# A change to a kernel

A Trainium2 kernel in Tile for eight cores. Each change is traced through the code before it is run; then its result is given, and at the end why.

## The inputs

From the reference program:

~~~python
kernel_name = 'mk_adj_resnorm_d4_adj_r2_82d9f9'
~~~

The reference program's inputs, by name, type and shape, before any split over the cores:

~~~text
x: bfloat16 [4096, 64]
adj: bfloat16 [4096, 4096]
L0_gnn_weight: bfloat16 [64, 64]
L0_gnn_bias: bfloat16 [64]
L1_gnn_W1: bfloat16 [64, 64]
L1_gnn_wih1: bfloat16 [192, 64]
L1_gnn_whh1: bfloat16 [192, 64]
L1_gnn_bih1: bfloat16 [192]
L1_gnn_bhh1: bfloat16 [192]
L1_gnn_W2: bfloat16 [64, 64]
L1_gnn_wih2: bfloat16 [192, 64]
L1_gnn_whh2: bfloat16 [192, 64]
L1_gnn_bih2: bfloat16 [192]
L1_gnn_bhh2: bfloat16 [192]
L2_gnn_W: bfloat16 [64, 64]
L3_gnn_W: bfloat16 [64, 128]
~~~

## The kernel

This version passes the check below. Lines that stand in the diff are not repeated here, as marked.

~~~python
# ... lines 1 to 3 stand in the diff
from concourse import mybir
DT = mybir.dt
# ... lines 6 to 14 stand in the diff
def input_shard_spec():
    return {"adj": (("core_a", "core_b", "hbm"), None)}
def kernel(tc, ins, outs):
    nc = tc.nc
# ... lines 19 to 383 stand in the diff
~~~

## The check

Each version is built for the chip and then run in the instruction-level simulator with its race detector on. The run must end, and the outputs must be finite and agree with the reference within bounds. A version can fail by a data race, a semaphore race, a deadlock, NaN or inf, wrong values, a read of memory that it has not written, or a refusal by the build. The simulator fills memory that was never written with NaN and refuses most reads of bytes that still belong to an earlier tile. Tile gives a tile its slot at its first write; tiles of one tag take their slots in the order in which the code first writes them, while other ready work may be reordered; a deadlock over slots is found when the kernel is built. The race detector takes semaphore waits and drains, with what follows from them, as order. Queue order serves between TensorE's matmuls and transposes, except in the row-tile case below; on another engine it does not order a compute instruction's write after an earlier compute instruction's read, whatever the distance. It also counts as data races, when nothing orders them, two engines on one PSUM bank and 32-partition quadrant, reads included; two matmuls from different row tiles of one tiling mode into one bank and quadrant; and two Pool instructions in which different Q7 cores both read or both write the same 16 partitions, the cores being counted from each operand's start partition. A wait on an engine's compute instruction covers its earlier compute instructions. Most reads of SBUF or PSUM bytes last written under another tensor's name are refused, padding included.

## Change 1, to the kernel above

~~~diff
--- before.py
+++ after.py
@@ -1,3 +1,4 @@
+import ml_dtypes
 import numpy as np
 import concourse.bass as bass
 import concourse.tile as tile
@@ -6,9 +7,7 @@
 ALU = mybir.AluOpType
 AF = mybir.ActivationFunctionType
 AX = mybir.AxisListType
-N = 4096
-D = 64
-R = 8
+ET = mybir.EngineType
 NB = 8
 CUT = 100.0
 EPS = 1e-5
@@ -19,365 +18,461 @@
     bf, f32, i16 = DT.bfloat16, DT.float32, DT.int16
     x, adj = ins["x"], ins["adj"]
     out = outs[0]
+    pe = nc.tensor
     eye = np.eye(128, dtype=np.float32)
     tri = np.zeros((128, 128), dtype=np.float32)
     for p in range(128):
         tri[p, :p] = -128.0
     cen = np.kron(np.eye(2), np.eye(64) - 1.0 / 64.0).astype(np.float32)
-    consts_np = np.concatenate([eye, tri, np.full((128, 128), -128.0, np.float32), cen, -128.0 * eye], axis=1)
+    consts_np = np.concatenate(
+        [eye, tri, np.full((128, 128), -128.0, np.float32), -128.0 * eye, cen], axis=1
+    ).astype(ml_dtypes.bfloat16)
     consts_d = nc.inline_tensor(consts_np, name="consts_np")
-    with tc.sbuf_pool(name="big", bufs=1) as big, tc.sbuf_pool(name="work", bufs=2) as work:
+    with (
+        tc.sbuf_pool(name="big", bufs=1) as big,
+        tc.sbuf_pool(name="l0", bufs=3) as l0,
+        tc.sbuf_pool(name="lw", bufs=2) as lw,
+        tc.psum_pool(name="ps", bufs=1) as psp,
+    ):
+        banks = [psp.tile([128, 512], f32, name=f"bank{i}") for i in range(8)]
         consts = big.tile([128, 640], bf, name="consts")
-        nc.gpsimd.dma_start(out=consts[:], in_=consts_d[:])
+        nc.scalar.dma_start(out=consts[:], in_=consts_d[:])
         ident = consts[:, 0:128]
         triw = consts[:, 128:256]
         onesw = consts[:, 256:384]
-        cenw = consts[:, 384:512]
-        m128 = consts[:, 512:640]
+        m128 = consts[:, 384:512]
+        cenw = consts[:, 512:640]
         xall = big.tile([128, NB, 256], bf, name="xall")
         adjr = [big.tile([128, 4, 512], bf, name=f"adjr{a}") for a in range(NB)]
         adjv = adj[:, :].rearrange("(p q) c -> p q c", q=4)
+        sync_order = tc.manual_schedule(engines={ET.SP})
+        sync_order.__enter__()
         for a in reversed(range(NB)):
             nc.sync.dma_start(out=adjr[a][:], in_=adjv[:, :, 512 * a : 512 * a + 512])
-        nc.scalar.dma_start(out=xall[:], in_=x[:, :].rearrange("(a p t) f -> p a (t f)", a=NB, p=128))
+            if a == NB - 2:
+                nc.sync.dma_start(out=xall[:], in_=x[:, :].rearrange("(a p t) f -> p a (t f)", a=NB, p=128))
         xown = big.tile([128, 4, 64], bf, name="xown")
         pid = nc.gpsimd.partition_id()
         nc.gpsimd.dma_start(
             out=xown[:], in_=x[bass.ds(pid * 512, 512), :].rearrange("(p t) f -> p t f", t=4)
         )
-        ones_row = big.tile([2, 256], bf, name="ones_row")
-        nc.vector.memset(ones_row[:], 1.0)
+        zt = big.tile([128, 512], bf, name="zt")
+        nc.vector.memset(zt[:], 0.0)
         ones64 = big.tile([128, 64], bf, name="ones64")
         nc.vector.memset(ones64[:], 1.0)
+        ones2 = big.tile([2, 128], bf, name="ones2")
+        nc.vector.memset(ones2[:], 1.0)
         epst = big.tile([128, 1], f32, name="epst")
         nc.vector.memset(epst[:], EPS)
-        gath = [big.tile([128, NB, 256], bf, name=f"gath{k}") for k in range(5)]
+        gath = [[big.tile([128, NB, 128], bf, name=f"gath{k}{c}") for c in range(2)] for k in range(5)]
         adjT = [big.tile([128, 4, 512], bf, name=f"adjT{a}") for a in range(NB)]
-        def bd_tile(name):
-            t = big.tile([128, 128], bf, name=name)
+        def bd_load(name, n, src):
+            t = big.tile([128, n, 128], bf, name=name)
             nc.gpsimd.memset(t[:], 0.0)
-            return t
-        def bd_fill(t, src, bias=None):
             for h in range(2):
                 s = slice(64 * h, 64 * h + 64)
-                if bias is None:
-                    nc.vector.tensor_copy(t[s, s], src[s, :])
+                nc.sync.dma_start(out=t[s, :, s], in_=src)
+            return t
+        one = lambda w: w[:, :].unsqueeze(1)
+        w0 = bd_load("w0", 1, one(ins["L0_gnn_weight"]))
+        b0 = big.tile([128, 1], bf, name="b0")
+        for h in range(2):
+            nc.sync.dma_start(
+                out=b0[64 * h : 64 * h + 64, :], in_=ins["L0_gnn_bias"][:].rearrange("(f o) -> f o", o=1)
+            )
+        gru_in = []
+        for k in (1, 2):
+            wd = bd_load(f"W{k}", 1, one(ins[f"L1_gnn_W{k}"]))
+            wih = bd_load(f"wih{k}", 3, ins[f"L1_gnn_wih{k}"][:, :].rearrange("(g o) f -> o g f", g=3))
+            whh = bd_load(f"whh{k}", 3, ins[f"L1_gnn_whh{k}"][:, :].rearrange("(g o) f -> o g f", g=3))
+            bt = big.tile([2, 4, 2, 64], bf, name=f"bt{k}")
+            nc.gpsimd.memset(bt[:], 0.0)
+            bi = ins[f"L1_gnn_bih{k}"][:].rearrange("(o g f) -> o g f", o=1, g=3)
+            bh = ins[f"L1_gnn_bhh{k}"][:].rearrange("(o g f) -> o g f", o=1, g=3)
+            for h in range(2):
+                nc.sync.dma_start(out=bt[0:1, 0:3, h, :], in_=bi)
+                nc.sync.dma_start(out=bt[1:2, 0:2, h, :], in_=bh[:, 0:2, :])
+                nc.sync.dma_start(out=bt[1:2, 3, h, :], in_=bh[:, 2, :])
+            gru_in.append((wd, wih, whh, bt))
+        w2 = bd_load("w2", 1, one(ins["L2_gnn_W"]))
+        w3 = bd_load("w3", 2, ins["L3_gnn_W"][:, :].rearrange("o (s f) -> o s f", s=2))
+        sync_order.__exit__(None, None, None)
+        def bview(i, n):
+            return banks[i][:].bitcast(bf)[:, 0:n]
+        def mm(o, lhsT, rhs, start, stop):
+            pe.matmul(o, lhsT=lhsT, rhs=rhs, start=start, stop=stop, skip_group_check=True)
+        w02T = big.tile([128, 256], bf, name="w02T")
+        w02c = big.tile([128, 256], bf, name="w02c")
+        w0c, w2c = w02c[:, 0:128], w02c[:, 128:256]
+        w3c = big.tile([128, 2, 128], bf, name="w3c")
+        gru = []
+        prep = []
+        def prep_a():
+            ps = bview(6, 256)
+            pe.transpose(ps[:, 0:128], w0[:, 0, :], ident)
+            pe.transpose(ps[:, 128:256], w2[:, 0, :], ident)
+            nc.vector.tensor_copy(w02T[:], ps)
+        def prep_b():
+            ps = banks[7][:, 0:256]
+            mm(ps[:, 0:128], w02T[:, 0:128], cenw, True, True)
+            mm(ps[:, 128:256], w02T[:, 128:256], cenw, True, True)
+            nc.vector.tensor_copy(w02c[:], ps)
+        def prep_c():
+            ps = banks[6][:, 0:256]
+            mm(ps[:, 0:128], w3[:, 0, :], cenw, True, True)
+            mm(ps[:, 128:256], w3[:, 1, :], cenw, True, True)
+            nc.vector.tensor_tensor(w3c[:, 0, :], ps[:, 0:128], cenw, op=ALU.add)
+            nc.vector.tensor_copy(w3c[:, 1, :], ps[:, 128:256])
+        prep += [prep_a, prep_b, prep_c]
+        for k in range(2):
+            wd, wih, whh, bt = gru_in[k]
+            wihT = big.tile([128, 384], bf, name=f"wihT{k}")
+            wh = big.tile([128, 3, 128], bf, name=f"wh{k}")
+            WT = big.tile([128, 128], bf, name=f"WT{k}")
+            wi = big.tile([128, 3, 128], bf, name=f"wi{k}")
+            gru.append((wi, wh, bt))
+            def p1(wih=wih, wihT=wihT):
+                ps = bview(7, 384)
+                for g in range(3):
+                    pe.transpose(ps[:, 128 * g : 128 * g + 128], wih[:, g, :], ident)
+                nc.vector.tensor_copy(wihT[:], ps)
+            def p2(whh=whh, wh=wh):
+                ps = bview(6, 384)
+                for g in range(3):
+                    pe.transpose(ps[:, 128 * g : 128 * g + 128], whh[:, g, :], ident)
+                nc.scalar.copy(wh[:].rearrange("p g o -> p (g o)"), ps)
+            def p3(wd=wd, WT=WT):
+                ps = bview(7, 128)
+                pe.transpose(ps, wd[:, 0, :], ident)
+                nc.vector.tensor_copy(WT[:], ps)
+            def p4(WT=WT, wihT=wihT, wi=wi):
+                ps = banks[6][:, 0:384]
+                mm(ps, WT[:], wihT[:], True, True)
+                nc.scalar.copy(wi[:].rearrange("p g o -> p (g o)"), ps)
+            prep += [p1, p2, p3, p4]
+        vl0 = l0.tile([128, 512], bf, name="vl")
+        nc.gpsimd.memset(vl0[:], 0.0)
+        nc.gpsimd.memset(vl0[0:1, :], -CUT)
+        vl = {0: vl0}
+        M, S2, V, W, G = {}, {}, {}, {}, {}
+        agg0 = banks[5][:, 0:256]
+        def tr(k, t):
+            a = NB - 1 - k
+            i = (2 * k + t // 2) % 3
+            if t == 0:
+                M[k] = l0.tile([128, 4, 512], bf, name="m")
+                S2[k] = l0.tile([128, 2, 512], bf, name="s2")
+                V[k] = l0.tile([128, 512], bf, name="v")
+                W[k] = l0.tile([128, 4, 512], i16, name="w")
+            pt = bview(i, 1024).rearrange("p (t n) -> p t n", t=2)
+            for q in range(4):
+                o = 256 * (q % 2) + 128 * (q // 2)
+                pe.transpose(pt[:, t % 2, o : o + 128], adjr[a][:, q, t::4], ident)
+            if t % 2 == 1:
+                dst = adjT[a][:, t - 1 : t + 1, :]
+                if t == 3 and (k == 0 or k % 4 == 3):
+                    nc.vector.tensor_copy(dst, pt)
                 else:
-                    nc.vector.tensor_scalar(t[s, s], src[s, :], bias[s, :], None, op0=ALU.add)
-        def center_fill(t, src):
-            ssum = work.tile([128, 1], f32, name="ssum")
-            nc.vector.reduce_sum(ssum[:], src, axis=AX.X)
-            nmean = work.tile([128, 1], f32, name="nmean")
-            nc.vector.tensor_scalar(nmean[:], ssum[:], -1.0 / 64.0, None, op0=ALU.mult)
-            bd_fill(t, src, nmean)
-        wq = nc.gpsimd
-        with tc.psum_pool(name="wps", bufs=1) as wps:
-            w0 = big.tile([128, 64], bf, name="w0")
+                    nc.scalar.copy(dst, pt)
+        def mask(k, tp):
+            a = NB - 1 - k
+            m = M[k]
+            nc.vector.tensor_scalar(
+                m[:, 2 * tp : 2 * tp + 2, :], adjT[a][:, 2 * tp : 2 * tp + 2, :], 0.0, None, op0=ALU.not_equal
+            )
+            nc.vector.tensor_tensor(S2[k][:, tp, :], m[:, 2 * tp, :], m[:, 2 * tp + 1, :], op=ALU.add)
+            if tp == 1:
+                eng = nc.vector if k == 0 else nc.gpsimd
+                eng.tensor_tensor(V[k][:], S2[k][:, 0, :], S2[k][:, 1, :], op=ALU.add)
+                if k < NB - 1:
+                    vl[k + 1] = l0.tile([128, 512], bf, name="vl")
+                    nc.gpsimd.tensor_tensor(vl[k + 1][:], vl[k][:], V[k][:], op=ALU.add)
+        def chain(k, s):
+            t = 3 - s
+            ch = banks[3 + k % 2][:]
+            if s == 0:
+                mm(ch, onesw, vl[k][:], True, False)
+                mm(ch, triw, V[k][:], False, True)
+            else:
+                mm(ch, m128, M[k][:, t + 1, :], False, True)
+            if t != 0:
+                G[k, t] = l0.tile([128, 512], i16, name="g")
+                nc.scalar.activation(G[k, t][:], ch, AF.Relu)
+            else:
+                nc.vector.scalar_tensor_tensor(W[k][:, t, :], ch, 0.0, M[k][:, t, :], op0=ALU.max, op1=ALU.mult)
+        def gate(k, s):
+            t = 3 - s
+            if t != 0:
+                nc.vector.tensor_tensor(
+                    W[k][:, t, :].bitcast(bf), G[k, t][:].bitcast(bf), M[k][:, t, :], op=ALU.mult
+                )
+        def agg(k, s):
+            t, a = 3 - s, NB - 1 - k
             for h in range(2):
-                wq.dma_start(out=w0[64 * h : 64 * h + 64, :], in_=ins["L0_gnn_weight"][:, :])
-            w0c = bd_tile("w0c")
-            center_fill(w0c, w0[:])
-            b0 = big.tile([1, 2, 64], bf, name="b0")
-            for h in range(2):
-                wq.dma_start(out=b0[:, h, :], in_=ins["L0_gnn_bias"][:].unsqueeze(0))
-            b0s = work.tile([1, 1], f32, name="b0s")
-            nc.vector.reduce_sum(b0s[:], b0[:, 0, :], axis=AX.X)
-            b0m = work.tile([1, 1], f32, name="b0m")
-            nc.vector.tensor_scalar(b0m[:], b0s[:], -1.0 / 64.0, None, op0=ALU.mult)
-            b0c = big.tile([1, 128], bf, name="b0c")
-            nc.vector.tensor_scalar(b0c[:], b0[:].rearrange("o h f -> o (h f)"), b0m[:], None, op0=ALU.add)
-            gru = []
-            for k in (1, 2):
-                Wd = big.tile([128, 64], bf, name=f"Wd{k}")
+                mm(
+                    agg0[64 * h : 64 * h + 64, :], xall[:, a, 64 * t : 64 * t + 64],
+                    W[k][:, t, 256 * h : 256 * h + 256].bitcast(bf),
+                    k == 0 and s == 0, k == NB - 1 and s == 3,
+                )
+        order = {ET.PE, ET.Activation, ET.DVE}
+        with tc.manual_schedule(engines=order):
+            for _ in range(5):
+                mm(banks[7][:], zt[:, 0:128], zt[:], True, True)
+            for t in range(4):
+                tr(0, t)
+            mask(0, 0)
+            mask(0, 1)
+            for t in range(4):
+                tr(1, t)
+            steps = {}
+            for k in range(NB):
+                for s in range(4):
+                    steps[4 * k + (k % 2) + 2 * s] = (k, s)
+            for u in range(39):
+                if u - 2 in steps:
+                    agg(*steps[u - 2])
+                if u in steps:
+                    chain(*steps[u])
+                if u - 1 in steps:
+                    gate(*steps[u - 1])
+                kk, t = u // 4 + 2, u % 4
+                if kk < NB:
+                    tr(kk, t)
+                if t == 0 and kk - 1 < NB:
+                    mask(kk - 1, 1)
+                if t == 3 and kk < NB:
+                    mask(kk, 0)
+                if u >= 26 and prep:
+                    prep.pop(0)()
+            while prep:
+                prep.pop(0)()
+        PN, TF, GT, AG = (4, 6), (4, 6), (2, 3), (0, 1)
+        DPS = 7
+        cs = [slice(0, 128), slice(128, 256)]
+        with (
+            tc.collective(
+                replica_groups=[list(range(8))], shared_outs=[g[:] for gg in gath for g in gg], sems=10
+            ) as cc,
+            tc.manual_schedule(engines={ET.PE}),
+        ):
+            pairs = [(a, t) for a in range(NB) for t in range(4)]
+            left = list(pairs)
+            def fill(n):
+                for _ in range(n):
+                    if left:
+                        a, t = left.pop(0)
+                        for h in range(2):
+                            mm(
+                                banks[DPS][64 * h : 64 * h + 64, 0:256], ones64[:],
+                                adjT[a][:, t, 256 * h : 256 * h + 256], (a, t) == (0, 0), not left,
+                            )
+                    else:
+                        mm(banks[5][:, 0:256], zt[:, 0:128], zt[:, 0:256], True, True)
+            def pn(c):
+                return banks[PN[c]][:, 0:128]
+            def tf(c, i=0):
+                return banks[TF[c]][:].bitcast(bf)[:, 512 + 128 * i : 640 + 128 * i]
+            def gt(c, i):
+                return banks[GT[c]][:, 128 * i : 128 * i + 128]
+            def ag(c):
+                return banks[AG[c]][:, 0:128]
+            def to_feat(node, c, dst, i=0, eng=None):
+                pe.transpose(tf(c, i), node, ident)
+                nc.scalar.copy(dst, tf(c, i))
+            def layer_norm(c, outs_):
+                ss = lw.tile([128, 2], f32, name=f"ss{c}")
                 for h in range(2):
-                    wq.dma_start(out=Wd[64 * h : 64 * h + 64, :], in_=ins[f"L1_gnn_W{k}"][:, :])
-                wT = {}
-                for nm in ("wih", "whh"):
-                    wd = big.tile([64, 3, 2, 64], bf, name=f"{nm}d{k}")
-                    for h in range(2):
-                        wq.dma_start(
-                            out=wd[:, :, h, :],
-                            in_=ins[f"L1_gnn_{nm}{k}"][:, :].rearrange("(g o) f -> o g f", g=3),
-                        )
-                    ps = wps.tile([128, 3, 64], bf, name="wtp")
-                    for g in range(3):
-                        nc.tensor.transpose(
-                            ps[:, g, :], wd[:, g, :, :].rearrange("o h f -> o (h f)"), ident[0:64, 0:64]
-                        )
-                    sb = big.tile([128, 3, 64], bf, name=f"{nm}T{k}")
-                    nc.vector.tensor_copy(sb[:], ps[:])
-                    wT[nm] = sb
-                psw = wps.tile([64, 128], bf, name="wwp")
-                nc.tensor.transpose(psw[:], Wd[:], ident)
-                WT = big.tile([64, 128], bf, name=f"WT{k}")
-                nc.vector.tensor_copy(WT[:], psw[:])
-                psc = wps.tile([128, 192], f32, name="wcp")
-                nc.tensor.matmul(
-                    psc[:], lhsT=WT[:], rhs=wT["wih"][0:64, :, :].rearrange("k g o -> k (g o)"), start=True, stop=True
-                )
-                wi, wh = [], []
-                for g in range(3):
-                    t = bd_tile(f"wi{k}{g}")
-                    bd_fill(t, psc[:, 64 * g : 64 * g + 64])
-                    wi.append(t)
-                    t = bd_tile(f"wh{k}{g}")
-                    bd_fill(t, wT["whh"][:, g, :])
-                    wh.append(t)
-                brz = big.tile([2, 2, 2, 64], bf, name=f"brz{k}")
-                bin_ = big.tile([1, 2, 64], bf, name=f"bin{k}")
-                bhn = big.tile([1, 2, 64], bf, name=f"bhn{k}")
-                bi, bh = ins[f"L1_gnn_bih{k}"], ins[f"L1_gnn_bhh{k}"]
-                for h in range(2):
-                    wq.dma_start(out=brz[0:1, :, h, :], in_=bi[0:128].rearrange("(o g f) -> o g f", o=1, g=2))
-                    wq.dma_start(out=brz[1:2, :, h, :], in_=bh[0:128].rearrange("(o g f) -> o g f", o=1, g=2))
-                    wq.dma_start(out=bin_[:, h, :], in_=bi[128:192].unsqueeze(0))
-                    wq.dma_start(out=bhn[:, h, :], in_=bh[128:192].unsqueeze(0))
-                gru.append((wi, wh, brz, bin_, bhn))
-            w2 = big.tile([128, 64], bf, name="w2")
-            for h in range(2):
-                wq.dma_start(out=w2[64 * h : 64 * h + 64, :], in_=ins["L2_gnn_W"][:, :])
-            w2c = bd_tile("w2c")
-            center_fill(w2c, w2[:])
-            w3 = big.tile([64, 2, 2, 64], bf, name="w3")
-            for h in range(2):
-                wq.dma_start(out=w3[:, :, h, :], in_=ins["L3_gnn_W"][:, :].rearrange("o (s f) -> o s f", s=2))
-            w3c = []
-            for s in range(2):
-                ps = wps.tile([128, 64], bf, name="w3p")
-                nc.tensor.transpose(ps[:], w3[:, s, :, :].rearrange("o h f -> o (h f)"), ident[0:64, 0:64])
-                t = bd_tile(f"w3c{s}")
-                center_fill(t, ps[:])
-                w3c.append(t)
-        with (
-            tc.psum_pool(name="ptp", bufs=2) as ptp,
-            tc.psum_pool(name="pch", bufs=3) as pch,
-            tc.psum_pool(name="pag", bufs=1) as pag,
-            tc.sbuf_pool(name="l0", bufs=3) as l0,
-        ):
-            vl = l0.tile([128, 512], bf, name="vl")
-            nc.vector.memset(vl[:], 0.0)
-            nc.vector.memset(vl[0:1, :], -CUT)
-            agg0 = pag.tile([128, 256], f32, name="agg0")
-            for a in reversed(range(NB)):
-                for tp in range(2):
-                    pt = ptp.tile([128, 2, 512], bf, name="pt")
-                    for t in range(2):
-                        for q in range(4):
-                            nc.tensor.transpose(
-                                pt[:, t, 256 * (q % 2) + 128 * (q // 2) : 256 * (q % 2) + 128 * (q // 2) + 128], adjr[a][:, q, 2 * tp + t :: 4], ident
-                            )
-                    if tp == 0:
-                        nc.scalar.copy(adjT[a][:, 0:2, :], pt[:])
-                    else:
-                        nc.vector.tensor_copy(adjT[a][:, 2:4, :], pt[:])
-                m = l0.tile([128, 4, 512], bf, name="m")
-                nc.vector.tensor_scalar(m[:], adjT[a][:], 0.0, None, op0=ALU.not_equal)
-                s2 = l0.tile([128, 2, 512], bf, name="s2")
-                nc.vector.tensor_tensor(s2[:], m[:, 0:2, :], m[:, 2:4, :], op=ALU.add)
-                v = l0.tile([128, 512], bf, name="v")
-                nc.vector.tensor_tensor(v[:], s2[:, 0, :], s2[:, 1, :], op=ALU.add)
-                ch = pch.tile([128, 512], f32, name="ch")
-                nc.tensor.matmul(ch[:], lhsT=triw, rhs=v[:], start=True, stop=False, skip_group_check=True)
-                nc.tensor.matmul(ch[:], lhsT=onesw, rhs=vl[:], start=False, stop=True, skip_group_check=True)
-                if a > 0:
-                    vl2 = l0.tile([128, 512], bf, name="vl")
-                    nc.vector.tensor_tensor(vl2[:], vl[:], v[:], op=ALU.add)
-                    vl = vl2
-                w = l0.tile([128, 4, 512], i16, name="w")
-                for t in reversed(range(4)):
-                    if t < 3:
-                        nc.tensor.matmul(
-                            ch[:], lhsT=m128, rhs=m[:, t + 1, :], start=False, stop=True, skip_group_check=True
-                        )
-                    if t % 2 == 1:
-                        g = l0.tile([128, 512], i16, name="g")
-                        nc.scalar.activation(g[:], ch[:], AF.Relu)
-                        nc.vector.tensor_tensor(
-                            w[:, t, :].bitcast(bf), g[:].bitcast(bf), m[:, t, :], op=ALU.mult
-                        )
-                    else:
-                        nc.vector.scalar_tensor_tensor(
-                            w[:, t, :], ch[:], 0.0, m[:, t, :], op0=ALU.max, op1=ALU.mult
-                        )
-                    for h in range(2):
-                        nc.tensor.matmul(
-                            agg0[64 * h : 64 * h + 64, :],
-                            lhsT=xall[:, a, 64 * t : 64 * t + 64],
-                            rhs=w[:, t, 256 * h : 256 * h + 256].bitcast(bf),
-                            start=(a == NB - 1 and t == 3),
-                            stop=(a == 0 and t == 0),
-                            skip_group_check=True,
-                        )
-            agg0s = big.tile([128, 256], bf, name="agg0s")
-            nc.scalar.mul(agg0s[:], agg0[:], float(2.0 ** (127 - CUT)))
-        def permT(t):
-            return t.rearrange("p (c h) f -> p c h f", c=2)
-        with (
-            tc.psum_pool(name="pb", bufs=1) as pb,
-            tc.sbuf_pool(name="lw", bufs=2) as lw,
-            tc.collective(replica_groups=[list(range(8))], shared_outs=[g[:] for g in gath], sems=5) as cc,
-        ):
-            def to_feat(node, name):
-                ps = pb.tile([128, 2, 128], bf, name="tf")
-                for c in range(2):
-                    nc.tensor.transpose(ps[:, c, :], node[:, 2 * c : 2 * c + 2, :].rearrange("p h f -> p (h f)"), ident)
-                sb = big.tile([128, 256], bf, name=name)
-                nc.vector.tensor_copy(sb[:], ps[:].rearrange("k c p -> k (c p)"))
-                return sb
-            def node_mm(ps, terms, rank1=None):
-                for c in range(2):
-                    n = len(terms) + (rank1 is not None)
-                    for i, (ft, wt) in enumerate(terms):
-                        nc.tensor.matmul(
-                            ps[:, c, :], lhsT=ft[:, 128 * c : 128 * c + 128], rhs=wt,
-                            start=(i == 0), stop=(i == n - 1), skip_group_check=True,
-                        )
-                    if rank1 is not None:
-                        nc.tensor.matmul(
-                            ps[:, c, :], lhsT=ones_row[0:1, 0:128], rhs=rank1, start=False, stop=True,
-                            skip_group_check=True,
-                        )
-            def layer_norm(ps, name, extra=None):
-                sq = lw.tile([128, 256], bf, name="sq")
-                nc.scalar.activation(sq[:], ps[:].rearrange("p c k -> p (c k)"), AF.Square)
-                ss = lw.tile([128, 4], f32, name="ss")
-                nc.vector.reduce_sum(ss[:], sq[:].rearrange("p (g f) -> p g f", f=64), axis=AX.X)
-                sd = lw.tile([128, 4], f32, name="sd")
+                    sq = lw.tile([128, 64], bf, name=f"sq{c}{h}")
+                    v = pn(c)[:, 64 * h : 64 * h + 64]
+                    nc.scalar.activation(sq[:], v, AF.Square, accum_out=ss[:, h : h + 1])
+                sd = lw.tile([128, 2], f32, name=f"sd{c}")
                 nc.scalar.activation(sd[:], ss[:], AF.Sqrt, bias=epst[:], scale=1.0 / 64.0)
-                rs = lw.tile([128, 4], f32, name="rs")
+                rs = lw.tile([128, 2], f32, name=f"rs{c}")
                 nc.vector.reciprocal(rs[:], sd[:])
-                res = []
-                psv = ps[:].rearrange("p c (h f) -> p c h f", h=2)
-                for nm, ex in ((name, None),) + (((name + "s", extra),) if extra is not None else ()):
+                pv = pn(c).rearrange("p (h f) -> p h f", h=2)
+                for o, ex in outs_:
                     sc = rs
                     if ex is not None:
-                        sc = lw.tile([128, 4], f32, name="rse")
+                        sc = lw.tile([128, 2], f32, name=f"rse{c}")
                         nc.vector.tensor_tensor(sc[:], rs[:], ex, op=ALU.mult)
-                    o = big.tile([128, 4, 64], bf, name=nm)
-                    scb = sc[:].rearrange("p (c h) -> p c h", c=2).unsqueeze(3).to_broadcast([128, 2, 2, 64])
-                    nc.vector.tensor_tensor(permT(o[:]), psv, scb, op=ALU.mult)
-                    res.append(o)
-                return res
-            def exchange(k, payload):
+                    nc.vector.tensor_tensor(
+                        o.rearrange("p (h f) -> p h f", h=2), pv,
+                        sc[:].unsqueeze(2).to_broadcast([128, 2, 64]), op=ALU.mult,
+                    )
+            def send(k, c, payload):
                 cc.remote_dma_broadcast_einops(
-                    gath[k][:], payload[:].rearrange("p t f -> p (t f)"), remote_sem=cc.sems[k],
-                    repeat="R p f -> S p R f",
+                    gath[k][c][:], payload, remote_sem=cc.sems[2 * k + c], repeat="R p f -> S p R f"
                 )
-                cc.wait_inc(cc.sems[k], 16, acquire=[gath[k][:]])
-            def spmm(lhs, name="agg", post=None):
-                ps = pb.tile([128, 256], f32, name="agg")
+            def recv(k):
+                for c in range(2):
+                    cc.wait_inc(cc.sems[2 * k + c], 16, acquire=[gath[k][c][:]])
+            def spmm(k, p, c, start, stop):
                 for a in range(NB):
-                    for t in range(4):
+                    for t in range(2):
                         for h in range(2):
-                            nc.tensor.matmul(
-                                ps[64 * h : 64 * h + 64, :], lhsT=lhs(a, t),
-                                rhs=adjT[a][:, t, 256 * h : 256 * h + 256],
-                                start=(a == 0 and t == 0),
-                                stop=(a == NB - 1 and t == 3 and post is None),
-                                skip_group_check=True,
+                            mm(
+                                ag(c)[64 * h : 64 * h + 64, :], gath[k][p][:, a, 64 * t : 64 * t + 64],
+                                adjT[a][:, 2 * p + t, 256 * h + 128 * c : 256 * h + 128 * c + 128],
+                                start and (a, t) == (0, 0), stop and (a, t) == (NB - 1, 1),
                             )
-                if post is not None:
-                    nc.tensor.matmul(ps[:], lhsT=ident, rhs=post, start=False, stop=True, skip_group_check=True)
-                return ps
-            xoT = to_feat(xown, "xoT")
-            pn = pb.tile([128, 2, 128], f32, name="pn")
-            node_mm(pn, [(xoT, cenw), (agg0s, w0c[:])], rank1=b0c[:])
-            (x1,) = layer_norm(pn, "x1")
-            exchange(0, x1)
-            x1T = to_feat(x1, "x1T")
-            dps = spmm(lambda a, t: ones64[:])
-            deg = big.tile([128, 256], f32, name="deg")
-            nc.vector.tensor_scalar(deg[:], dps[:], 1.0, None, op0=ALU.add)
-            rdeg = big.tile([128, 256], f32, name="rdeg")
-            nc.vector.reciprocal(rdeg[:], deg[:])
-            dcl = big.tile([128, 256], f32, name="dcl")
-            nc.vector.tensor_scalar(dcl[:], rdeg[:], 0.0, 1e35, op0=ALU.max, op1=ALU.min)
-            dsq = big.tile([128, 256], f32, name="dsq")
-            nc.scalar.activation(dsq[:], dcl[:], AF.Sqrt)
-            dinv = big.tile([128, 256], f32, name="dinv")
-            nc.vector.scalar_tensor_tensor(dinv[:], deg[:], 0.0, dsq[:], op0=ALU.is_gt, op1=ALU.mult)
-            dinvb = big.tile([128, 256], bf, name="dinvb")
-            nc.vector.tensor_copy(dinvb[:], dinv[:])
-            dnp = pb.tile([128, 2, 128], bf, name="tf")
-            for c in range(2):
-                nc.tensor.transpose(dnp[:, c, :], dinvb[:, 128 * c : 128 * c + 128], ident)
-            dnode = big.tile([128, 4], f32, name="dnode")
-            nc.vector.tensor_copy(
-                dnode[:].rearrange("p (c h) -> p c h", c=2),
-                dnp[:].rearrange("p c (h f) -> p c h f", h=2)[:, :, :, 0],
-            )
-            def gru_layer(k, g, hT):
-                wi, wh, brz, bin_, bhn = gru[k]
-                pr = pb.tile([128, 256], f32, name="pr")
-                pz = pb.tile([128, 256], f32, name="pz")
-                pi = pb.tile([128, 256], f32, name="pi")
-                ph = pb.tile([128, 256], f32, name="ph")
-                fl = lambda t: t.rearrange("o h f -> o (h f)")
-                for i, ps in ((0, pr), (1, pz)):
-                    nc.tensor.matmul(ps[:], lhsT=fl(brz[:, i, :, :]), rhs=ones_row[:], start=True, stop=False, skip_group_check=True)
-                    nc.tensor.matmul(ps[:], lhsT=wh[i][:], rhs=hT[:], start=False, stop=False, skip_group_check=True)
-                nc.tensor.matmul(pi[:], lhsT=fl(bin_[:]), rhs=ones_row[0:1, :], start=True, stop=False, skip_group_check=True)
-                nc.tensor.matmul(ph[:], lhsT=fl(bhn[:]), rhs=ones_row[0:1, :], start=True, stop=False, skip_group_check=True)
-                nc.tensor.matmul(ph[:], lhsT=wh[2][:], rhs=hT[:], start=False, stop=True, skip_group_check=True)
-                hn = lw.tile([128, 256], f32, name="hn")
-                nc.vector.tensor_copy(hn[:], ph[:])
-                ag = spmm(lambda a, t: gath[g][:, a, 64 * t : 64 * t + 64])
-                ags = lw.tile([128, 256], bf, name="ags")
-                nc.vector.tensor_copy(ags[:], ag[:])
-                for i, ps in ((0, pr), (2, pi), (1, pz)):
-                    nc.tensor.matmul(ps[:], lhsT=wi[i][:], rhs=ags[:], start=False, stop=True, skip_group_check=True)
-                r = lw.tile([128, 256], f32, name="r")
-                nc.scalar.activation(r[:], pr[:], AF.Sigmoid)
-                z = lw.tile([128, 256], bf, name="z")
-                nc.scalar.activation(z[:], pz[:], AF.Sigmoid)
-                omz = lw.tile([128, 256], bf, name="omz")
-                nc.scalar.activation(omz[:], pz[:], AF.Sigmoid, scale=-1.0)
-                t1 = lw.tile([128, 256], f32, name="t1")
-                nc.vector.tensor_tensor(t1[:], r[:], hn[:], op=ALU.mult)
-                t2 = lw.tile([128, 256], f32, name="t2")
-                nc.vector.tensor_tensor(t2[:], t1[:], pi[:], op=ALU.add)
-                zx = lw.tile([128, 256], bf, name="zx")
-                nc.vector.tensor_tensor(zx[:], z[:], hT[:], op=ALU.mult)
-                n = lw.tile([128, 256], bf, name="n")
+            def node(name):
+                return big.tile([128, 2, 128], bf, name=name)
+            def feat(name):
+                return big.tile([128, 256], bf, name=name)
+            xoT = feat("xoT")
+            xown2 = xown[:].rearrange("p (c h) f -> p c (h f)", c=2)
+            for c in range(2):
+                pe.transpose(tf(c), xown2[:, c, :], ident)
+                nc.vector.tensor_scalar(xoT[:, cs[c]], tf(c), b0[:], None, op0=ALU.add)
+            agg0s = feat("agg0s")
+            for c in range(2):
+                (nc.scalar.mul if c else nc.vector.tensor_scalar_mul)(
+                    agg0s[:, cs[c]], agg0[:, cs[c]], float(2.0 ** (127 - CUT))
+                )
+            x1, x1T = node("x1"), feat("x1T")
+            for c in range(2):
+                mm(pn(c), xoT[:, cs[c]], cenw, True, False)
+                mm(pn(c), agg0s[:, cs[c]], w0c, False, True)
+            for c in range(2):
+                layer_norm(c, [(x1[:, c, :], None)])
+                send(0, c, x1[:, c, :])
+            recv(0)
+            fill(9)
+            for c in range(2):
+                to_feat(x1[:, c, :], c, x1T[:, cs[c]])
+            def gru_pre(k, c, hT):
+                wi, wh, bt = gru[k]
+                for i in range(4):
+                    mm(gt(c, i), bt[:, i, :, :].rearrange("o h f -> o (h f)"), ones2[:], True, False)
+                    if i != 2:
+                        mm(gt(c, i), wh[:, min(i, 2), :], hT[:, cs[c]], False, i == 3)
+            def gru_post(k, c, hT):
+                wi, wh, bt = gru[k]
+                ags = lw.tile([128, 128], bf, name=f"ags{c}")
+                nc.vector.tensor_copy(ags[:], ag(c))
+                for i in (0, 2, 1):
+                    mm(gt(c, i), wi[:, i, :], ags[:], False, True)
+                r = lw.tile([128, 128], f32, name=f"r{c}")
+                nc.scalar.activation(r[:], gt(c, 0), AF.Sigmoid)
+                z = lw.tile([128, 128], bf, name=f"z{c}")
+                nc.scalar.activation(z[:], gt(c, 1), AF.Sigmoid)
+                omz = lw.tile([128, 128], bf, name=f"omz{c}")
+                nc.scalar.activation(omz[:], gt(c, 1), AF.Sigmoid, scale=-1.0)
+                t1 = lw.tile([128, 128], f32, name=f"t1{c}")
+                nc.vector.tensor_tensor(t1[:], r[:], gt(c, 3), op=ALU.mult)
+                t2 = lw.tile([128, 128], f32, name=f"t2{c}")
+                nc.vector.tensor_tensor(t2[:], t1[:], gt(c, 2), op=ALU.add)
+                zx = lw.tile([128, 128], bf, name=f"zx{c}")
+                nc.vector.tensor_tensor(zx[:], z[:], hT[:, cs[c]], op=ALU.mult)
+                n = lw.tile([128, 128], bf, name=f"n{c}")
                 nc.scalar.activation(n[:], t2[:], AF.Tanh)
-                t3 = lw.tile([128, 256], bf, name="t3")
+                t3 = lw.tile([128, 128], bf, name=f"t3{c}")
                 nc.vector.tensor_tensor(t3[:], omz[:], n[:], op=ALU.mult)
                 return t3, zx
-            t3, zx = gru_layer(0, 0, x1T)
-            pn1 = pb.tile([128, 2, 128], f32, name="pn")
-            node_mm(pn1, [(zx, ident), (t3, ident)])
-            h1 = big.tile([128, 4, 64], bf, name="h1")
-            nc.vector.tensor_scalar(
-                permT(h1[:]), pn1[:].rearrange("p c (h f) -> p c h f", h=2), 0.0, None, op0=ALU.max
-            )
-            exchange(1, h1)
-            h1T = to_feat(h1, "h1T")
-            t3, zx = gru_layer(1, 1, h1T)
-            hp = lw.tile([128, 256], bf, name="hp")
-            nc.vector.tensor_tensor(hp[:], t3[:], zx[:], op=ALU.add)
-            hr = lw.tile([128, 256], bf, name="hr")
-            nc.vector.tensor_scalar(hr[:], hp[:], 0.0, None, op0=ALU.max)
-            pn2 = pb.tile([128, 2, 128], f32, name="pn")
-            node_mm(pn2, [(x1T, cenw), (hr, cenw)])
-            x2, y2 = layer_norm(pn2, "x2", dnode[:])
-            exchange(2, y2)
-            x2T = to_feat(x2, "x2T")
-            y2T = to_feat(y2, "y2T")
-            ag = spmm(lambda a, t: gath[2][:, a, 64 * t : 64 * t + 64], post=y2T[:])
-            ags = lw.tile([128, 256], bf, name="ags")
-            nc.vector.tensor_tensor(ags[:], ag[:], dinv[:], op=ALU.mult)
-            pn3 = pb.tile([128, 2, 128], f32, name="pn")
-            node_mm(pn3, [(x2T, cenw), (ags, w2c[:])])
-            (x3,) = layer_norm(pn3, "x3")
-            exchange(3, x3)
-            x3T = to_feat(x3, "x3T")
-            ag = spmm(lambda a, t: gath[3][:, a, 64 * t : 64 * t + 64])
-            ags = lw.tile([128, 256], bf, name="ags")
-            nc.vector.tensor_tensor(ags[:], ag[:], rdeg[:], op=ALU.mult)
-            pn4 = pb.tile([128, 2, 128], f32, name="pn")
-            node_mm(pn4, [(x3T, cenw), (x3T, w3c[0][:]), (ags, w3c[1][:])])
-            (x4,) = layer_norm(pn4, "x4")
-            exchange(4, x4)
-            nc.sync.dma_start(
-                out=out[:, :].rearrange("(a p t) f -> p a (t f)", a=NB, p=128), in_=gath[4][:]
-            )
+            for c in range(2):
+                gru_pre(0, c, x1T)
+            fill(7)
+            for c in range(2):
+                spmm(0, 0, c, True, False)
+            spmm(0, 1, 0, False, True)
+            tz = [gru_post(0, 0, x1T)]
+            spmm(0, 1, 1, False, True)
+            tz.append(gru_post(0, 1, x1T))
+            fill(4)
+            h1, h1T = node("h1"), feat("h1T")
+            for c in range(2):
+                t3, zx = tz[c]
+                mm(pn(c), zx[:], ident, True, False)
+                mm(pn(c), t3[:], ident, False, True)
+                nc.vector.tensor_scalar(h1[:, c, :], pn(c), 0.0, None, op0=ALU.max)
+                send(1, c, h1[:, c, :])
+                fill(4)
+            recv(1)
+            for c in range(2):
+                to_feat(h1[:, c, :], c, h1T[:, cs[c]])
+            for c in range(2):
+                gru_pre(1, c, h1T)
+            fill(len(left))
+            deg = big.tile([128, 256], f32, name="deg")
+            rdeg = big.tile([128, 256], f32, name="rdeg")
+            dcl = big.tile([128, 256], f32, name="dcl")
+            dsq = big.tile([128, 256], f32, name="dsq")
+            dinv = big.tile([128, 256], f32, name="dinv")
+            dinvb = big.tile([128, 256], bf, name="dinvb")
+            nc.vector.tensor_scalar(deg[:], banks[DPS][:, 0:256], 1.0, None, op0=ALU.add)
+            for c in range(2):
+                nc.vector.reciprocal(rdeg[:, cs[c]], deg[:, cs[c]])
+            nc.vector.tensor_scalar(dcl[:], rdeg[:], 0.0, 1e35, op0=ALU.max, op1=ALU.min)
+            nc.scalar.activation(dsq[:], dcl[:], AF.Sqrt)
+            nc.vector.scalar_tensor_tensor(dinv[:], deg[:], 0.0, dsq[:], op0=ALU.is_gt, op1=ALU.mult)
+            nc.vector.tensor_copy(dinvb[:], dinv[:])
+            dnode = big.tile([128, 2, 2], f32, name="dnode")
+            for c in range(2):
+                spmm(1, 0, c, True, False)
+            spmm(1, 1, 0, False, True)
+            for c in range(2):
+                pe.transpose(tf(c, 1), dinvb[:, cs[c]], ident)
+                nc.vector.tensor_copy(dnode[:, c, :], tf(c, 1).rearrange("p (h f) -> p h f", h=2)[:, :, 0])
+            tz = [gru_post(1, 0, h1T)]
+            spmm(1, 1, 1, False, True)
+            tz.append(gru_post(1, 1, h1T))
+            x2, y2, x2T, y2T = node("x2"), node("y2"), feat("x2T"), feat("y2T")
+            for c in range(2):
+                mm(pn(c), x1T[:, cs[c]], cenw, True, False)
+            fill(4)
+            for c in range(2):
+                t3, zx = tz[c]
+                hp = lw.tile([128, 128], bf, name=f"hp{c}")
+                nc.vector.tensor_tensor(hp[:], t3[:], zx[:], op=ALU.add)
+                hr = lw.tile([128, 128], bf, name=f"hr{c}")
+                nc.vector.tensor_scalar(hr[:], hp[:], 0.0, None, op0=ALU.max)
+                mm(pn(c), hr[:], cenw, False, True)
+                fill(2)
+            for c in range(2):
+                layer_norm(c, [(y2[:, c, :], dnode[:, c, :]), (x2[:, c, :], None)])
+                send(2, c, y2[:, c, :])
+            recv(2)
+            fill(4)
+            for c in range(2):
+                to_feat(y2[:, c, :], c, y2T[:, cs[c]])
+                to_feat(x2[:, c, :], c, x2T[:, cs[c]], i=1)
+            fill(6)
+            def tail(k, scale, w):
+                for c in range(2):
+                    spmm(k, 0, c, k != 2, False)
+                for c in range(2):
+                    spmm(k, 1, c, False, True)
+                    ags = lw.tile([128, 128], bf, name=f"ags{c}")
+                    nc.vector.tensor_tensor(ags[:], ag(c), scale[:, cs[c]], op=ALU.mult)
+                    if c == 0:
+                        a0 = ags
+                    else:
+                        fill(1)
+                    if c == 1:
+                        mm(pn(0), a0[:], w, False, True)
+                        fill(2)
+                        mm(pn(1), ags[:], w, False, True)
+                fill(6)
+            for c in range(2):
+                mm(ag(c), ident, y2T[:, cs[c]], True, False)
+                mm(pn(c), x2T[:, cs[c]], cenw, True, False)
+            tail(2, dinv, w2c)
+            x3, x3T = node("x3"), feat("x3T")
+            for c in range(2):
+                layer_norm(c, [(x3[:, c, :], None)])
+                send(3, c, x3[:, c, :])
+            recv(3)
+            for c in range(2):
+                to_feat(x3[:, c, :], c, x3T[:, cs[c]])
+            for c in range(2):
+                mm(pn(c), x3T[:, cs[c]], w3c[:, 0, :], True, False)
+            fill(8)
+            tail(3, rdeg, w3c[:, 1, :])
+            x4 = node("x4")
+            for c in range(2):
+                layer_norm(c, [(x4[:, c, :], None)])
+                send(4, c, x4[:, c, :])
+            recv(4)
+            outv = out[:, :].rearrange("(a p c h) f -> c p a (h f)", a=NB, p=128, c=2)
+            for c in range(2):
+                (nc.scalar if c else nc.sync).dma_start(out=outv[c], in_=gath[4][c][:])
~~~

### Trace

1. The hunks in order.
   - Imports and constants: adds `ml_dtypes`, drops `N`, `D`, `R`, adds `ET`.
   - Consts: the array becomes bf16, the order of `m128` and `cenw` is swapped, and the load moves to the scalar queue.
   - PSUM: the pools give way to eight whole-bank tiles `banks[0..7]`.
   - Inputs: SP order is fixed. `bd_load` fills block-diagonal weights by DMA, and `bt` holds the GRU biases on two partitions.
   - `prep`: weight folding in banks 6 and 7.
   - Layer 0: `tr`/`mask`/`chain`/`gate`/`agg` interleaved by `u`, in banks 0-5, with `l0` tags of 3 slots.
   - Collective: ten semaphores, `gath[k][c]` halves, `fill` in bank 7 or 5, and `pn`/`tf`/`gt`/`ag` column views of banks 4/6, 2/3 and 0/1.
   - Tail: layers 1-3 split by c, with the output stored by two DMAs.

2. Consts. `[eye, tri, full, -128*eye, cen]` is 640 columns. `m128 = consts[:, 384:512]` meets `-128*eye`, and `cenw = consts[:, 512:640]` meets `cen`. The array is now bf16, so the scalar queue's DMA needs no cast, which the Trainium skill reserves for SWDGE. This closes.

3. Weights. `bd_load` memsets `t` on Pool, then SP writes both diagonal blocks, so every byte is written. In `bt`, row 0 holds bih for gates 0-2 and row 1 holds bhh for gates 0-1 plus slot 3. The memset covers row 1 slot 2 and row 0 slot 3. `w02T` is transposed before serving as lhsT, which gives `w0 @ cen`. `WT` as lhsT gives `W @ wih.T`. The two column groups of `prep_b` and `prep_c` each finish in one matmul, so clearing a neighbour's bits cannot hurt them.

4. Layer 0 schedule. `steps[4k + k%2 + 2s]` gives k=0: 0,2,4,6; k=1: 5,7,9,11; k=2: 8,10,12,14; k=7: 29,31,33,35. No key repeats. Is bank 3 reused too early? k=0 ends at u=6 and k=2 starts at u=8, so it is not.
   - `V[1]` and `vl[2]` come from `mask(1,1)` at u=0, and `chain(1,0)` reads `V[1]` at u=5.
   - `V[2]` comes at u=4 and is used at u=8.
   - `V[7]` comes from `mask(7,1)` at u=24 and is used at u=29.
   - The last agg is at u=37, inside `range(39)`.

5. Could the three slots of tag `m` form a cycle? `M[k+3]` is first written by `mask(k+3,0)` at u=4k+7. The last read of `M[k]` is `chain(k,3)` at u=4k+6 or 4k+7, and `chain` precedes `mask` within a trip. `W[k]` is first written at u=4k+k%2+1, while the latest agg of `W[k-3]` is at most 4k-3. `vl[k+3]` is written at u=4k+4, after `chain(k,0)` at no later than 4k+1. The slots close.

6. PSUM in layer 0. `agg0` lives in bank 5 and starts only at `k == 0 and s == 0`. The two h halves write partitions 0-63 and 64-127, which are different quadrants, so neither start clears the other. Transposes use banks 0-2 and never touch an open group. Each chain bank holds one group over all 512 columns.

7. `fill`. Calls before the drain of `left` total 9+7+4+4+4 = 28, and `fill(len(left))` issues the other 4 of 32. Bank 7 starts once per half and ends with `not left` true. `deg` reads it afterwards. Later fills write bank 5, whose `agg0` was already scaled into `agg0s`.

8. Does a `tf` transpose break an open `pn` group in the same bank? The Trainium skill's PSUM page says a 2-byte transpose clears the bank's bits as `first_mm` does. The `xoT` transposes precede the first `pn` start. The `x1` transposes follow its finish. The `dnode` transposes lie between the h1 result and `mm(pn(c), x1T..., True, False)`. The x2/y2 and x3 transposes precede their next starts. No `pn` group is cut.

9. `gt` views. `gt(c, i)` is `banks[GT[c]][:, 128*i : 128*i+128]`: four fp32 groups of 128 columns fill one 2 KiB bank. `gru_pre` runs:
   - i=0: `mm(gt(c,0), bt..., ones2, True, False)`, then wh[0] with start False. Columns 0-127 hold bias + wh·h with bits set.
   - i=1: start True at columns 128-255, then wh[1].
   - i=2: start True, bias only.
   - i=3: start True at columns 384-511, then wh[2] accumulates onto it.

   Each output has M=128, so every start covers all four quadrants. The PSUM page gives the zero region as the whole bank over those quadrants, clearing bits but not data. The start of i=1 therefore clears the bits of columns 0-127. After the start of i=3, only columns 384-511 have bits set.

10. Is anything added afterwards to groups 0-2? `gru_post` issues `for i in (0, 2, 1): mm(gt(c, i), wi[:, i, :], ags[:], False, True)`. These have start False onto clear bits, so each overwrites. For c=0, bank 2, gate r becomes only `wi[0]·ags`: `bih_r + bhh_r + whh_r·h` is lost. Gate z loses the same terms, and gate 2 loses `bih_n`. Gate 3 survives, since nothing writes it later and `t1` reads it intact. Bank 3 (c=1) behaves identically.

11. Could scheduling repair this? `tc.manual_schedule(engines={ET.PE})` fixes PE as written, and matmuls complete in program order. The `spmm` and `fill` matmuls in between write banks 0, 1 and 7 only, so no bit in bank 2 or 3 is set again. The old code had separate tiles `pr`, `pz`, `pi`, `ph`, hence separate banks. `skip_group_check=True` removes the group check, so no refusal is to be expected there.

12. Size of the error. For k=0, h is the layer-normed x1, of unit size, and the whole hidden projection vanishes from both r and z. z mixes `n` with `h` through `t3` and `zx`, so h1 shifts. The same loss recurs for k=1. Layer norm rescales but does not restore direction. All values remain finite, since sigmoid and tanh are bounded.

13. The rest, briefly. `spmm` pairs `gath[k][p]` half t with `adjT[a][:, 2p+t, 256h+128c...]`, matching the transpose offset `256*(q%2)+128*(q//2)`. Each half has its own semaphore `sems[2k+c]` awaited for 16 with an acquire. In `tail(2)`, `ag(c)` is started by the y2T matmul in its own bank, then spmm has start False. `ss` is written by both accumulator outputs before `sd`. No read of unwritten bytes was found.

14. Weighing. The clearing of gates 0-2 by later starts in the same bank is certain on every schedule and raises no error of its own. No slot cycle, unwritten read or semaphore fault precedes it. The forecast is finite but wrong outputs. The residual doubt is the tolerance of the comparison and an unseen build rule.

Verdict before the run: it gives wrong values (chance of passing: 7 in 100).

### Result

The version read memory that it had not written, or went out of bounds.

~~~text
concourse.bass_interp.WorkerFailure: Worker process crashed during simulation: 1 (exit code 1), 2 (exit code 1), 3 (exit code 1), 4 (exit code 1), 5 (exit code 1), 6 (exit code 1), 7 (exit code 1), 8 (exit code 1)
Worker 1 raised RuntimeError: Attempt to read data for sbuf tensor s2_273 (id: 69) accessed memory that's uninitialized
(The other workers' errors are in this exception's `raised`, and on stderr.)
~~~

## Trying a fix

The message reports an uninitialized read of `s2_273`, an SBUF tile of tag `s2`. `mask(k, tp)` writes only `S2[k][:, tp, :]`, and at `tp == 1` both halves are added into `V[k]`. Before the trips stand `mask(0, 0)`, `mask(0, 1)` and the four `tr(1, t)`. At u=0, kk is 2, so `mask(1, 1)` runs; the first `mask(kk, 0)`, at u=3, serves k=2. The added schedule never calls `mask(1, 0)`, so `S2[1][:, 0, :]` and `M[1][:, 0:2, :]` stay unwritten. Step 4 missed this. A repair must write both, once adjT[6] holds slices 0 and 1: a call before `steps = {}` does. Steps 9 and 10 found a separate fault: four starts share each `gt` bank. Starting only at `i == 0` clears the bank once and keeps every bias.

~~~diff
--- before.py
+++ after.py
@@ -225,4 +225,5 @@
             for t in range(4):
                 tr(1, t)
+            mask(1, 0)
             steps = {}
             for k in range(NB):
@@ -344,5 +345,5 @@
                 wi, wh, bt = gru[k]
                 for i in range(4):
-                    mm(gt(c, i), bt[:, i, :, :].rearrange("o h f -> o (h f)"), ones2[:], True, False)
+                    mm(gt(c, i), bt[:, i, :, :].rearrange("o h f -> o (h f)"), ones2[:], i == 0, False)
                     if i != 2:
                         mm(gt(c, i), wh[:, min(i, 2), :], hT[:, cs[c]], False, i == 3)
~~~

Every k from 0 to 7 now gets both mask calls, the k=1 pair before `chain(1, 0)` at u=5. The first writes of tags `m` and `s2` still run in the order of k, with three slots for k=0 to 2, so no cycle arises. In banks 2 and 3, gates 1 to 3 overwrite onto cleared bits, and every later matmul adds. The remaining risk is a race or a tolerance failure in the collective half, which no run has yet reached. Chance of passing: 85 in 100.

The patched version passed the check.

The run confirms that the two edits together pass; the patched version was not run on a chip. The patch cures the missing half at its source and gives up no part of the change. With `mask(1, 0)` the unwritten read is gone. The `i == 0` edit was never run apart from it, so the run does not prove that the four starts alone would have failed the check, though the PSUM rule supports the edit.

## Why change 1 failed

The deciding rule is the check's: most reads of unwritten memory are refused, and the add's read of `S2[1]` is one of them. Before the change nothing could be missed, because each trip wrote all of `m` with one `tensor_scalar` and all of `s2` with one `tensor_tensor`. The change split both writes by `tp` and spread the calls over a prologue and the loop.

The call `mask(1, 1)` does its add into `V[1]` on Pool, and only `mask(1, 0)` would write the half that it reads first. S2[1] is the second tile of a three-slot tag, so no earlier tile of the tag had written that slot either. All other S2[k] get both halves, so the refused tile is S2[1]. The missing `mask(1, 0)` would also have written `M[1][:, 0:2, :]`, which `chain` and `gate` read.

A chip would be harmed (not run): by the code, half of M[1] would hold leftover bytes and V[1] would be summed from leftover bytes of S2[1], and these feed the layer 0 weights and every later `vl`.

The trace in hindsight. Step 4 went wrong. It says "`V[1]` and `vl[2]` come from `mask(1,1)` at u=0" and assumed that both halves of S2[1] existed. Listing the `mask(k, tp)` calls would have shown the gap. Step 13's "No read of unwritten bytes was found" is false for the same reason, and so is step 14's claim that no unwritten read precedes the wrong values. Step 5 never asked whether M[1] receives its first half.

Steps 9 to 11 name a second fault: four starts in one bank, each clearing the earlier gates' bits. The PSUM page of the Trainium skill supports it. The simulator stopped the failing version before reaching it, so its effect was not run. In the patched version only the first start remains, and the later groups overwrite onto clear bits in disjoint columns.

To carry over. When a loop is software-pipelined by hand, list every (item, half) call of each stage across prologue and loop, and check that each half is written before its first reader. A stage that starts at item 2 in the loop needs items 0 and 1 in the prologue.
